# A change to a kernel

A Trainium2 kernel in raw Bass. Each change is traced through the code before it is run; then its result is given, and at the end why.

## The inputs

The reference program's inputs, by name, type and shape:

~~~text
L0_attn_x: float32 [2, 2048, 256]
L0_attn_W_in: float32 [256, 1024]
L0_attn_conv_w: float32 [4, 1, 512]
L0_attn_conv_b: float32 [512]
L0_attn_W_x: float32 [512, 96]
L0_attn_W_dt: float32 [64, 512]
L0_attn_b_dt: float32 [512]
L0_attn_A_log: float32 [512, 16]
L0_attn_D: float32 [512]
L0_attn_W_out: float32 [512, 256]
L0_ffn_gate_w: float32 [15, 256]
L0_ffn_fc1_w: float32 [15, 512, 256]
L0_ffn_fc1_b: float32 [15, 512]
L0_ffn_geglu_mult: float32 [15, 256]
L0_ffn_fc2_w: float32 [15, 256, 256]
L0_ffn_fc2_b: float32 [15, 256]
L0_ffn_s_fc1_w: float32 [1024, 256]
L0_ffn_s_fc1_b: float32 [1024]
L0_ffn_s_geglu_mult: float32 [512]
L0_ffn_s_fc2_w: float32 [256, 512]
L0_ffn_s_fc2_b: float32 [256]
~~~

## The kernel

This version passes the check below. Parts that the changes do not touch are left out, as marked.

~~~python
import concourse.bass as bass
from concourse import mybir
from contextlib import ExitStack
def mamba_moe_block(nc, x, w_in, conv_w, conv_b, w_x, w_dt, b_dt, a_log, d_skip, w_out, gate_w,
                    packs, fc2_b, ident_in, tri_in, prio_in, restart_in, tiles_in, out):
    fp32 = mybir.dt.float32
    u32 = mybir.dt.uint32
    ALU = mybir.AluOpType
    ACT = mybir.ActivationFunctionType
    AX = mybir.AxisListType
    P = 128
    B, L, DM = x.shape
    KM = DM // P
    ND = w_out.shape[1]
    DIN = ND * P
    R = w_dt.shape[0]
    N = a_log.shape[1] // ND
    XD = w_x.shape[2]
    TAPS = conv_w.shape[2]
    HALO = TAPS - 1
    TC = 512
    NT = TC // P
    CPB = L // TC
    NC = B * CPB
    TT = NC * NT
    E = gate_w.shape[2]
    TOPK = 3
    NF = 2
    F = NF * P
    W1, B1, W2, MU = 0, KM * 2 * F, KM * 2 * F + 2 * NF, KM * 2 * F + 2 * NF + NF * DM
    PACK = MU + NF
    ST = 256
    NST = ST // P
    NS = 2
    NG = N // NS
    DAR = 4
    SLOT_TILES = NC * NG
    MAXT = B * L // ST
    assert packs.shape[2] == PACK and packs.shape[0] == E + 2 and NG % 2 == 0 and NC % 2 == 0
    assert SLOT_TILES >= (TOPK * B * L + E * (ST - 1)) // ST
    xf = x.rearrange("b (t p) d -> p (b t) d", p=P)
    xc = x.rearrange("b (c t p) d -> (b c) p t d", p=P, t=NT)
    outc = out.rearrange("b (c t p) d -> (b c) p t d", p=P, t=NT)
    def dram(name, shape):
        return nc.dram_tensor(name, shape, fp32, kind="Internal").ap()
    bc_dram = dram("bc_rows", [2, 2, N, TC])
    xnT_dram = dram("xn_transposed", [NC, P, KM * TC])
    part = dram("partial_sums", [NC, P, NT * DM])
    x_slots = dram("slot_inputs", [(SLOT_TILES + 3) * ST, DM])
    y_slots = dram("slot_outputs", [(SLOT_TILES + 2) * ST, DM])
    xsl = x_slots.rearrange("(g t p) d -> g p t d", p=P, t=NST)
    ysl = y_slots.rearrange("(g t p) d -> g p t d", p=P, t=NST)
    ctx = ExitStack()
    with ctx:
        def sb(name, shape, dt=fp32):
            return ctx.enter_context(nc.sbuf_tensor(name, shape, dt))
        def pb(name):
            return ctx.enter_context(nc.psum_tensor(name, [P, 512], fp32))
        def sem(name):
            return ctx.enter_context(nc.semaphore(name))
        ident = sb("ident", [P, P])
        tri = sb("tri", [P, P])
        ones = sb("ones", [P, P])
        prio = sb("prio", [P, TT * E])
        restart = sb("restart", [P, E * TT])
        tiles = sb("tiles", [P, SLOT_TILES])
        win = sb("win", [P, KM, 2 * DIN])
        wx = sb("wx", [P, ND, XD])
# ... lines 69 to 82 left out
        cv, u, delta, du = (region[:, i * ND * TC:(i + 1) * ND * TC].rearrange("p (d t) -> p d t", d=ND)
                            for i in range(4))
        gy = [region[:, i * TOPK * NT * DM:(i + 1) * TOPK * NT * DM].rearrange("p (k d) -> p k d", d=DM)
              for i in range(2)]
        scanbuf = sb("scanbuf", [P, (8 + DAR - 2) * NS * TC])
        tables = [scanbuf[:, i * TT * E:(i + 1) * TT * E] for i in range(14)]
        def group(i):
            return scanbuf[:, i * NS * TC:(i + 1) * NS * TC].rearrange("p (n t) -> p n t", n=NS)
        dBu, h, hC = [group(0), group(1)], [group(2), group(3)], [group(4), group(5)]
        dA = [group(6 + i) for i in range(DAR)]
        gated = scanbuf[:, 4 * ND * TC:5 * ND * TC].rearrange("p (d t) -> p d t", d=ND)
        spe, spw, spt, spl = (scanbuf[:, i * ND * TC:(i + 1) * ND * TC].rearrange("p (d t) -> p d t", d=ND)
                              for i in range(4))
# ... lines 96 to 105 left out
        rb = sb("rb", [P, TT])
        top = sb("top", [P, TOPK, TT])
        comb = sb("comb", [P, TT * (E + 1)])
        cnt = sb("cnt", [P, E])
        one_e = sb("one_e", [P, E])
        incl = sb("incl", [P, E])
        base = sb("base", [P, E])
        big = sb("big", [P, SLOT_TILES * E])
        tef = sb("tef", [P, SLOT_TILES])
        te = sb("te", [P, SLOT_TILES], u32)
        slot = sb("slot", [P, NC * TOPK * NT], u32)
        wk = sb("wk", [P, NC * TOPK * NT])
        ix = [sb(f"ix{i}", [P, TOPK * NT], u32) for i in range(4)]
        xa = sb("xa", [P, 2, NT, DM])
        xnT = [sb(f"xnT{i}", [P, KM, TC]) for i in range(2)]
# ... lines 121 to 129 left out
        act = [sb(f"act{i}", [P, NF, TC]) for i in range(2)]
        xs = [sb(f"xs{i}", [P, NST, DM]) for i in range(2)]
        xsT = [sb(f"xsT{i}", [P, KM, ST]) for i in range(2)]
        ys = [sb(f"ys{i}", [P, NST, DM]) for i in range(2)]
# ... lines 134 to 139 left out
        s_am = sem("decay_exponentiated")
        s_init = sem("constants_set")
        s_made = sem("constants_made")
        s_xq = [sem(f"x_quarter_{i}") for i in range(4)]
# ... lines 144 to 161 left out
        s_ix = sem("indices_copied")
        s_sc = [sem(f"rows_scattered_{i}") for i in range(4)]
        s_xt = [sem(f"xnT_loaded_{i}") for i in range(2)]
        s_xa = [sem(f"sums_loaded_{i}") for i in range(2)]
        s_xst = sem("sums_stored")
        s_ws = sem("shared_weights_loaded")
        s_ws2 = sem("shared_fc2_scaled")
# ... lines 169 to 172 left out
        s_oc = sem("shared_out_added")
# ... lines 174 to 180 left out
        s_cv = sem("conv_ready")
        s_halo = sem("halo_kept")
        s_u = sem("u_ready")
        s_xd = sem("xdbl_ready")
# ... lines 185 to 200 left out
        s_h = sem("h_ready")
        s_st = sem("state_kept")
        s_hC = sem("hC_ready")
        s_ns = sem("y_accumulated")
        s_yg = sem("y_gated")
        s_co = sem("chunk_out_ready")
        s_coc = sem("chunk_out_added")
        s_mw = [sem(f"expert_fc1_weights_{i}") for i in range(2)]
        s_mv = [sem(f"expert_fc2_weights_{i}") for i in range(2)]
        s_mx = [sem(f"slot_rows_{i}") for i in range(2)]
        s_mw2 = sem("expert_fc2_scaled")
        s_mT = sem("slot_rows_transposed")
        s_mTc = sem("slot_rowsT_copied")
        s_mf = sem("expert_fc1_ready")
        s_mg = sem("expert_gelu_ready")
        s_ma = sem("expert_product_ready")
        s_m2 = sem("expert_fc2_ready")
        s_my = sem("slot_out_copied")
        s_mys = [sem(f"slot_out_stored_{i}") for i in range(2)]
        s_gy = [sem(f"rows_gathered_{i}") for i in range(2)]
        s_ga = sem("gathered_added")
        s_gv = sem("gathered_steps")
        ROWS = (SLOT_TILES + 3) * ST // P
        RZ = 8
        CR = 2 * ND
        HS = 1
        H2, H4 = 2, 4
        NCONST = 14 * 16
        INIT = 4
        VFRONT = 2
        VCONV = ND * (TAPS - 1)
        fc1_banks = (*fh, po)
        def dtbank(d):
            return y[(d + 2) % 4]
        def ybank(j):
            return (fh[1], fh[2], y[0], y[1], fh[1], fh[2], y[2], y[3])[j]
        def by_tile(t):
            return t[:, :].rearrange("p (t e) -> p t e", e=E)
        def over_e(r):
            return r.unsqueeze(2).to_broadcast([P, TT, E])
        def plain(eng):
            eng.sem_inc(s_mark, 1)
        def pairs(eng):
            plain(eng)
            with eng.Fori(0, NC // 2) as i:
                for q in range(2):
                    yield i * 2 + q, q, i
        def later_pairs(eng):
            plain(eng)
            with eng.Fori(0, NC // 2 - 1) as i:
                for q in range(2):
                    yield i * 2 + (2 + q), q, i + 1
        def fours(eng):
            plain(eng)
            with eng.Fori(0, NC // 4) as i:
                for j in range(4):
                    yield i * 4 + j, j, i
        def chunks(eng):
            plain(eng)
            with eng.Fori(0, B) as b:
                for cc in range(CPB):
                    yield b * CPB + cc, cc, b
        def groups(eng, c):
            plain(eng)
            with eng.Fori(0, NG // 2) as i:
                for q in range(2):
                    yield i * 2 + q, c * NG + i * 2 + q, q, c * (NG // 2) + i
        block = ctx.enter_context(nc.Block())
        @block.sync
        def _(sp):
# ... lines 271 to 290 left out
            def load_sums(src, c, parity):
                sp.dma_start(xa[:, parity, :, :], src[bass.ds(c, 1)]
                             .rearrange("a p t d -> (a p) t d")).then_inc(s_xa[parity], 16)
            def store_sums(dst, c, parity, stored):
                sp.dma_start(dst[bass.ds(c, 1)].rearrange("a p t d -> (a p) t d"), xa[:, parity, :, :])\
                    .then_inc(s_xst, 16)
                sp.wait_ge(s_xst, stored * 16)
                plain(sp)
            def load_xnT(c, parity):
                sp.dma_start(xnT[parity][:, :, :], xnT_dram[bass.ds(c, 1)]
                             .rearrange("a p (k t) -> (a p) k t", k=KM)).then_inc(s_xt[parity], 16)
            partc = part.rearrange("c p (t d) -> c p t d", d=DM)
            for q in range(2):
                sp.wait_ge(s_xts[q], NC * 8 + HS)
            sp.wait_ge(s_lgf, NC + CR)
            for q in range(2):
                load_sums(xc, q, q)
                load_xnT(q, q)
            plain(sp)
            with sp.Fori(0, NC // 2 - 1) as turn:
                for q in range(2):
                    c = turn * 2 + q
                    sp.wait_ge(s_oc, (c + 1) * 4 + H4)
                    store_sums(partc, c, q, c + 1)
                    load_sums(xc, c + 2, q)
                    load_xnT(c + 2, q)
            for q in range(2):
                sp.wait_ge(s_oc, (NC - 2 + q + 1) * 4 + H4)
                store_sums(partc, NC - 2 + q, q, NC - 2 + q + 1)
                if q == 0:
                    load_sums(partc, 0, 0)
                    load_xnT(0, 0)
            for j in range(4):
                sp.wait_ge(s_sc[j], NC * TOPK * NT * 4)
            sp.dma_start(xs[0][:, :, :], xsl[2]).then_inc(s_mx[0], 16)
            for c, cc, b in chunks(sp):
                sp.wait_ge(s_xdc, c + 1)
                sp.dma_start(bc_dram[cc % 2].rearrange("s n t -> (s n) t"), xdb[R:XD, :]).then_inc(s_bcd, 16)
                sp.wait_ge(s_bcd, (c + 1) * 16 + HS)
                for n, g, q, pair in groups(sp, c):
                    sp.wait_ge(s_h, (g - 1) * ND + CR)
                    sp.wait_ge(s_hC, (g - 1) * ND + CR)
                    for k, t in enumerate((Bb, Cb)):
                        sp.dma_start(t[q], bc_dram[cc % 2, k, bass.ds(n * NS, NS), :].partition_broadcast(P))\
                            .then_inc(s_bcl[q], 16)
                    sp.wait_ge(s_ma, g - 1 + H2)
                    plain(sp)
                    e = sp.value_load(te[0:1, bass.ds(g, 1)], min_val=0, max_val=E - 1)
                    weights = packs[bass.ds(e, 1)].rearrange("a p w -> (a p) w")
                    sp.dma_start(wp[q][:, 0:W2], weights[:, 0:W2]).then_inc(s_mw[q], 16)
                    sp.wait_ge(s_mT, g + HS)
                    sp.dma_start(xs[1 - q][:, :, :], xsl[bass.ds(g + 3, 1)].rearrange("a p t d -> (a p) t d"))\
                        .then_inc(s_mx[1 - q], 16)
                    sp.wait_ge(s_m2, g + CR)
                    sp.dma_start(wp[q][:, W2:PACK], weights[:, W2:PACK]).then_inc(s_mv[q], 16)
                following = c + 1 if cc < CPB - 1 else b * (-CPB) + CPB
                load_xnT(following, 1 - cc % 2)
                if cc > 0:
                    sp.wait_ge(s_coc, c * 4 + 2 + HS)
                    store_sums(partc, c - 1, 1 - cc % 2, c + NC)
                load_sums(partc, following, 1 - cc % 2)
                if cc == CPB - 1:
                    sp.wait_ge(s_coc, (c + 1) * 4 + HS)
                    store_sums(partc, c, cc % 2, c + 1 + NC)
            load_sums(partc, 1, 1)
            plain(sp)
            with sp.Fori(0, NC // 2 - 1) as turn:
                for q in range(2):
                    c = turn * 2 + q
                    sp.wait_ge(s_ga, c + 1 + CR)
                    plain(sp)
                    store_sums(outc, c, q, c + 1 + 2 * NC)
                    load_sums(partc, c + 2, q)
            for q in range(2):
                sp.wait_ge(s_ga, NC - 2 + q + 1 + CR)
                store_sums(outc, NC - 2 + q, q, 3 * NC - 1 + q)
            sp.wait_ge(s_xt[0], (NC + 1) * 16)
        @block.tensor
        def _(pe):
            pe.wait_ge(s_const0, 32)
            def logits(c, j):
                pe.wait_ge(s_xnT, (c + 1) * KM + CR)
                for t in range(NT):
                    for m in range(KM):
                        mm = pe.matmul(po[:, bass.ds(c * (NT * E) + t * E, E)], xnT[j % 2][:, m, t * P:(t + 1) * P],
                                       gw[:, m, :], start=(m == 0), stop=(m == KM - 1))
                mm.then_inc(s_lgf, 1)
            for c, j, turn in fours(pe):
                pe.wait_ge(s_stage[j], (turn + 1) * 16)
                pe.wait_ge(s_xnT, (c - 1) * KM + CR)
# ... lines 381 to 389 left out
            def rank():
                pe.wait_ge(s_init, INIT)
                pe.wait_ge(s_mask, 1)
                pe.wait_ge(s_oc, 4 + H4)
                pe.matmul(y[2][:, 0:TT * E], tri[:, :], tables[3], start=True, stop=True).then_inc(s_rank, 1)
                pe.matmul(y[3][:, 0:TT * E], ones[:, :], tables[3], start=True, stop=True).then_inc(s_rank, 1)
            def shared(c, q, turn, with_ranks=False):
                for i in range(2):
# ... lines 398 to 402 left out
                    for k, ft in enumerate((NF, NF + 1, 0, 1)):
                        pe.wait_ge(s_g if k < NF else s_a, (w - 1) * NF + k % NF + 1 + H2)
                        for m in range(KM):
                            mm = pe.matmul(fc1_banks[k][:, :], w1[i][:, m, ft * P:(ft + 1) * P], xnT[q][:, m, :],
                                           start=(m == 0), stop=(m == KM - 1))
                        mm.then_inc(s_f1, 1)
                for i in range(2):
                    if with_ranks and i == 1:
                        pe.wait_ge(s_rkc, 1)
                    pe.wait_ge(s_a, (c * 2 + i + 1) * NF + H2)
                    for half in range(2):
                        pe.wait_ge(s_oc, c * 4 + i * 2 + half - 3 + H4)
# ... lines 415 to 427 left out
            def state_sum(d, k):
                pe.wait_ge(s_hC, k + 1 + CR)
                for i in range(NS):
                    mm = pe.matmul(y[d][:, :], ident[:, :], hC[d % 2][:, i, :], start=False, stop=False,
                                   skip_group_check=True)
                mm.then_inc(s_ns, 1)
            pe.wait_ge(s_made, 1 + ND)
            def turn_rows(i, arrived):
                pe.wait_ge(s_mx[i], arrived)
                for t in range(NST):
                    for m in range(KM):
                        mm = pe.transpose(fh[0][:, m * ST + t * P:m * ST + (t + 1) * P],
                                          xs[i][:, t, m * P:(m + 1) * P], ident[:, :])
                mm.then_inc(s_mT, 1)
            def expert_in(i, bank, first):
                for f in range(NF):
                    ft = first + f
                    for m in range(KM):
                        mm = pe.matmul(fh[bank][:, f * ST:(f + 1) * ST], w1[i][:, m, ft * P:(ft + 1) * P],
                                       xsT[i][:, m, :], start=(m == 0), stop=(m == KM - 1))
                mm.then_inc(s_mf, 1)
            def expert_out(i):
                for t in range(NST):
                    for f in range(NF):
                        mm = pe.matmul(po[:, t * DM:(t + 1) * DM], act[i][:, f, t * P:(t + 1) * P], w2[i][:, f, :],
                                       start=(f == 0), stop=(f == NF - 1))
                mm.then_inc(s_m2, 1)
            def project(c):
                pe.wait_ge(s_yg, (c + 1) * ND + H4)
                for half in range(2):
                    for t in range(2):
                        tok = (half * 2 + t) * P
                        for d in range(ND):
                            mm = pe.matmul(fh[1 + half][:, t * DM:(t + 1) * DM], gated[:, d, tok:tok + P], wout[:, d, :],
                                           start=(d == 0), stop=(d == ND - 1))
                    mm.then_inc(s_co, 1)
            pe.wait_ge(s_oc, NC * 4 + H4)
            turn_rows(0, 16)
            for c, cc, b in chunks(pe):
                pe.wait_ge(s_xt[cc % 2], (b * (CPB // 2) + (cc // 2 + 1 + NC // 2)) * 16)
                pe.wait_ge(s_ma, c * NG + H2)
                def in_project(j, former):
                    if former is not None:
                        pe.wait_ge(s_ipc, c * 2 * ND + former + 1)
                    for m in range(KM):
                        mm = pe.matmul(ybank(j)[:, :], win[:, m, j * P:(j + 1) * P], xnT[cc % 2][:, m, :],
                                       start=(m == 0), stop=(m == KM - 1))
                    mm.then_inc(s_ip, 1)
                if cc == 0:
                    pe.wait_ge(s_coc, c * 4 + HS)
                in_project(0, None)
                in_project(1, None)
                pe.wait_ge(s_yg, c * ND - 2 + H4)
                in_project(2, None)
                in_project(3, None)
                in_project(4, 0)
                in_project(5, 1)
                pe.wait_ge(s_yg, c * ND + H4)
                in_project(6, None)
                in_project(7, None)
                pe.wait_ge(s_ipc, (c + 1) * 2 * ND)
                for d in range(ND):
                    pe.wait_ge(s_u, c * ND + d + 1)
                    mm = pe.matmul(y[0][0:XD, :], wx[:, d, :], u[:, d, :], start=(d == 0), stop=(d == ND - 1))
# ... lines 492 to 494 left out
                    mm = pe.transpose(y[1][0:E + 1, t * P:(t + 1) * P], combc[:, t, :], ident[:, :])
                mm.then_inc(s_ct, 1)
                pe.wait_ge(s_xdc, c + 1)
                for d in range(ND):
                    if d == ND - 1:
                        pe.wait_ge(s_ctc, c + 1 + HS)
                    pe.matmul(dtbank(d)[:, :], wdt[:, d * P:(d + 1) * P], xdb[0:R, :],
                              start=True, stop=True).then_inc(s_dt, 1)
                for half in range(2):
                    for t in range(2):
                        tok = (half * 2 + t) * P
                        mm = pe.matmul(fh[1 + half][:, t * DM:(t + 1) * DM], combT[:, tok:tok + P], b2[:, :],
                                       start=True, stop=True)
                    mm.then_inc(s_co, 1)
                pe.wait_ge(s_coc, c * 4 + 2 - (2 if cc > 0 else 0) + HS)
                if cc > 0:
                    project(c - 1)
                pe.wait_ge(s_spz, (c + 1) * ND)
                for d in range(ND):
                    pe.matmul(y[d][:, :], dskip[:, d, :], u[:, d, :], start=True, stop=False,
                              skip_group_check=True)
                pe.wait_ge(s_coc, c * 4 + 2 + HS)
                for n, g, q, pair in groups(pe, c):
                    k = g * ND
                    pe.wait_ge(s_mTc, g + 1)
                    pe.wait_ge(s_mw[q], (pair + 1) * 16)
                    pe.wait_ge(s_ma, g + H2)
                    expert_in(q, 1, NF)
                    turn_rows(1 - q, (pair + 1 + q) * 16)
                    state_sum(0, k)
                    expert_in(q, 2, 0)
                    state_sum(1, k + 1)
                    pe.wait_ge(s_mw2, g + HS)
                    pe.wait_ge(s_my, g + 1 + HS)
                    expert_out(1 - q)
                    state_sum(2, k + 2)
                    state_sum(3, k + 3)
                if cc == CPB - 1:
                    pe.wait_ge(s_ma, (c + 1) * NG + H2)
                    project(c)
            pe.wait_ge(s_my, SLOT_TILES + 1 + HS)
            pe.wait_ge(s_mw2, SLOT_TILES + HS)
            expert_out(1)
        @block.scalar
        def _(sa):
            sa.wait_ge(s_var, 1)
            sa.activation(dev[:, :], var[:, :], ACT.Sqrt).then_inc(s_sd, 1)
            sa.wait_ge(s_init, INIT)
            slots_by_p = x_slots.rearrange("(p r) d -> p r d", p=P)
            def zero_fill(first, rows):
                sa.dma_start(slots_by_p[:, bass.ds(first, rows), :], zero[:, :].unsqueeze(1).to_broadcast([P, rows, DM]))\
                    .then_inc(s_zf, 16)
            for c, q, turn in pairs(sa):
                sa.wait_ge(s_T, c + 1 + CR)
                sa.wait_ge(s_lgf, c - 1 + CR)
                sa.wait_ge(s_xts[q], turn * 16 + HS)
                for m in range(KM):
                    sa.activation(xnT[q][:, m, :], y[2 * q + m][:, :], ACT.Copy).then_inc(s_xnT, 1)
# ... lines 553 to 571 left out
            def copy_rowsT(i, g):
                sa.wait_ge(s_mT, g + 1 + HS)
                sa.activation(xsT[i][:, :, :], fh[0][:, :].rearrange("p (k s) -> p k s", k=KM), ACT.Copy)\
                    .then_inc(s_mTc, 1)
            def store_slots(g, q, turn):
                sa.wait_ge(s_m2, g + CR)
                sa.wait_ge(s_mys[q], turn * 16 + HS)
                sa.activation(ys[q][:, :, :], po[:, :].rearrange("p (t d) -> p t d", d=DM), ACT.Copy)\
                    .then_inc(s_my, 1)
                sa.wait_ge(s_my, g + 1 + HS)
                sa.dma_start(ysl[bass.ds(g, 1)].rearrange("a p t d -> (a p) t d"), ys[q][:, :, :])\
                    .then_inc(s_mys[q], 16)
            sa.wait_ge(s_made, 1 + ND)
            sa.wait_ge(s_oc, NC * 4 + H4)
            for c, cc, b in chunks(sa):
                sa.wait_ge(s_halo, c + HS)
                def take(j):
                    sa.wait_ge(s_ip, c * 2 * ND + j + 1)
                    if j < ND:
                        i = sa.activation(xr[:, j, HALO:], ybank(j)[:, :], ACT.Copy)
                    else:
                        i = sa.activation(sres[:, j - ND, :], ybank(j)[:, :], ACT.Silu)
                    i.then_inc(s_ipc, 1)
                def conv_silu(d):
                    sa.wait_ge(s_cv, c * ND + d + 1)
                    sa.activation(u[:, d, :], cv[:, d, :], ACT.Silu).then_inc(s_u, 1)
# ... lines 598 to 607 left out
                sa.wait_ge(s_xd, c + 1)
                sa.wait_ge(s_bcd, c * 16 + HS)
                sa.activation(xdb[:, :], y[0][0:XD, :], ACT.Copy).then_inc(s_xdc, 1)
                sa.wait_ge(s_ct, c + 1)
                sa.activation(combT[:, :], y[1][0:E + 1, :], ACT.Copy).then_inc(s_ctc, 1)
                for d in range(ND):
                    sa.wait_ge(s_dt, c * ND + d + 1)
                    sa.activation(spe[:, d, :], dtbank(d)[:, :], ACT.Abs, bias=bdt[:, d:d + 1]).then_inc(s_spa, 1)
                for d in range(ND):
                    sa.wait_ge(s_spa, c * ND + d + 1)
                    sa.activation(spe[:, d, :], spe[:, d, :], ACT.Exp, scale=-1.0).then_inc(s_spe, 1)
                for d in range(ND):
                    sa.wait_ge(s_spw, c * ND + d + 1)
                    sa.activation(spl[:, d, :], spw[:, d, :], ACT.Ln).then_inc(s_spl, 1)
                if cc > 0:
                    sa.wait_ge(s_co, c * 4 + 2 + HS)
                sa.wait_ge(s_dl, (c + 1) * ND)
                def decay(d, g, n):
                    sa.wait_ge(s_h, g * ND + d - (DAR - 1) + CR)
                    for i in range(NS):
                        e = sa.activation(dA[d % DAR][:, i, :], delta[:, d, :], ACT.Exp,
                                          scale=am[:, bass.ds(n * NS + (d * N + i), 1)])
                    e.then_inc(s_dA, 1)
                for n, g, q, pair in groups(sa, c):
                    copy_rowsT(q, g)
                    decay(0, g, n)
                    decay(1, g, n)
                    decay(2, g, n)
                    store_slots(g, q, pair)
                    decay(3, g, n)
                    sa.wait_ge(s_mf, g * 2 + 1)
                    sa.wait_ge(s_m2, g + CR)
                    for f in range(NF):
                        e = sa.activation(act[q][:, f, 0:ST], fh[1][:, f * ST:(f + 1) * ST], ACT.Gelu,
                                          bias=wp[q][:, B1 + NF + f:B1 + NF + f + 1])
                    e.then_inc(s_mg, 1)
            for i in range(2):
                store_slots(SLOT_TILES + i, i, SLOT_TILES // 2)
        @block.gpsimd
        def _(gp):
            gp.memset(zero[:, :], 0.0).then_inc(s_init, 1)
            gp.memset(ones[:, :], 1.0).then_inc(s_init, 1)
            gp.memset(one_e[:, :], 1.0).then_inc(s_init, 1)
            gp.memset(comb[:, :], 1.0).then_inc(s_init, 1)
            for q in (s_T, s_xnT, s_lgf, s_ga, s_h, s_hC, s_ns, s_m2):
                gp.sem_inc(q, CR)
            for q in (s_g, s_a, s_ma):
                gp.sem_inc(q, H2)
            for q in (s_oc, s_yg):
                gp.sem_inc(q, H4)
            for q in (s_halo, s_bcd, s_st, s_coc, s_ctc, s_mT, s_mw2, s_my, s_co):
                gp.sem_inc(q, HS)
            for q in (*s_xts, *s_mys):
                gp.sem_inc(q, HS)
            def indices(c, q, use):
                gp.tensor_copy(ix[q][:, :], slot[:, bass.ds(c * (TOPK * NT), TOPK * NT)]).then_inc(s_ix, 1)
                gp.wait_ge(s_ix, use + 1)
            gp.wait_ge(s_slot, 2)
            gp.wait_ge(s_zf, (NC + 1) * 16)
            gp.wait_ge(s_T, NC + CR)
            plain(gp)
            with gp.Fori(0, NC // 4) as turn:
# ... lines 670 to 676 left out
                for j in range(4):
                    gp.wait_ge(s_st2[j], (turn + 1) * 16)
                    plain(gp)
                    for k in range(TOPK * NT):
                        gp.indirect_dma_start(x_slots[:, :], bass.IndirectOffsetOnAxis(ix[j][:, k:k + 1], 0),
                                              stage[j][:, k % NT, :], None).then_inc(s_sc[j], 16)
                for j in range(4):
                    gp.wait_ge(s_sc[j], (turn + 1) * (TOPK * NT * 16))
                plain(gp)
            for c, cc, b in chunks(gp):
                for d in range(2):
                    gp.wait_ge(s_spz, c * ND + d + 1)
                    gp.wait_ge(s_spt, c * ND + d + 1)
                    gp.tensor_tensor(spt[:, d, :], delta[:, d, :], spt[:, d, :], ALU.subtract).then_inc(s_spr, 1)
                for d in range(2):
                    gp.wait_ge(s_dl, c * ND + d + 1)
                    gp.tensor_tensor(du[:, d, :], delta[:, d, :], u[:, d, :], ALU.mult).then_inc(s_dup, 1)
                for n, g, q, pair in groups(gp, c):
                    gp.wait_ge(s_bcl[q], (pair + 1) * 32)
                    for d in range(ND):
                        k = g * ND + d
                        gp.wait_ge(s_h, k + 1 + CR)
                        gp.wait_ge(s_ns, k - 1 + CR)
                        gp.tensor_tensor(hC[d % 2], h[d % 2], Cb[q], ALU.mult).then_inc(s_hC, 1)
            gp.wait_ge(s_mys[0], (SLOT_TILES // 2 + 1) * 16 + HS)
            gp.wait_ge(s_mys[1], (SLOT_TILES // 2 + 1) * 16 + HS)
            gp.wait_ge(s_coc, NC * 4 + HS)
            for c, q, turn in pairs(gp):
                gp.wait_ge(s_ga, c - 1 + CR)
                plain(gp)
                indices(c, q, c + NC)
                plain(gp)
                for j in range(TOPK * NT):
                    gp.indirect_dma_start(gy[q][:, j, :], None, y_slots[:, :],
                                          bass.IndirectOffsetOnAxis(ix[q][:, j:j + 1], 0)).then_inc(s_gy[q], 16)
        @block.vector
        def _(dv):
            class Steps:
                before, steps = 0, 0
                def done(self, ins):
                    ins.then_inc(s_v, 1)
                    self.steps += 1
                def settle(self):
                    dv.wait_ge(s_v, self.before + self.steps)
                def chain(self, ins):
                    self.done(ins)
                    self.settle()
# ... lines 724 to 755 left out
            def scale_w2(i, inc_sem):
                for f in range(NF):
                    m = dv.tensor_scalar(w2[i][:, f, :], w2[i][:, f, :], wp[i][:, MU + f:MU + f + 1], None, ALU.mult)
                m.then_inc(inc_sem, 1)
            for i in range(2):
                scale_w2(i, s_ws2)
            sc, lg, sm, mask = (by_tile(tables[i]) for i in range(4))
            oh = [by_tile(tables[4 + k]) for k in range(TOPK)]
            eq, tot, inc, exc, pos = (tables[7 + i] for i in range(5))
            pr = by_tile(prio)
            def choose(k):
                left = sm if k else sc
                fr.chain(dv.tensor_reduce(top[:, k, :], left, AX.X, ALU.max))
                fr.chain(dv.tensor_tensor(by_tile(eq), left, over_e(top[:, k, :]), ALU.is_equal))
                fr.chain(dv.tensor_tensor(by_tile(eq), by_tile(eq), pr, ALU.mult))
                fr.chain(dv.tensor_reduce(rb[:, :], by_tile(eq), AX.X, ALU.max))
                fr.chain(dv.tensor_tensor(oh[k], by_tile(eq), over_e(rb[:, :]), ALU.is_equal))
                fr.chain(dv.scalar_tensor_tensor(out=tables[2], in0=tables[4 + k], scalar=-2.0,
                                                 in1=tables[2] if k else tables[0], op0=ALU.mult, op1=ALU.add))
            def multiply(c, i):
                for f in range(NF):
                    w = c * 2 + i
                    dv.wait_ge(s_f1, w * 2 * NF + NF + f + 1)
                    dv.wait_ge(s_g, w * NF + f + 1 + H2)
                    a = act[i][:, f, :]
                    dv.scalar_tensor_tensor(out=a, in0=fc1_banks[NF + f][:, :], scalar=wp[i][:, B1 + f:B1 + f + 1],
                                            in1=a, op0=ALU.add, op1=ALU.mult).then_inc(s_a, 1)
            def add_shared(c, q, turn, i):
                dv.wait_ge(s_xa[q], (turn + 1) * 16)
                for k in (2 * i, 2 * i + 1):
                    dv.wait_ge(s_o, c * 4 + k + 1)
                    dv.wait_ge(s_oc, c * 4 + k + H4)
                    half = k % 2
                    rows = xa[:, q, 2 * half:2 * half + 2, :]
                    dv.tensor_tensor(rows, rows, y[k][:, :].rearrange("p (t d) -> p t d", d=DM), ALU.add)\
                        .then_inc(s_oc, 1)
# ... lines 792 to 810 left out
            fr.chain(dv.reciprocal(rb[:, :], ra[:, :]))
            wk4 = wk[:, :].rearrange("p (c k t) -> p k c t", k=TOPK, t=NT)
            for k in range(TOPK):
                fr.done(dv.tensor_tensor(wk4[:, k], top[:, k, :].rearrange("p (c t) -> p c t", t=NT),
                                         rb[:, :].rearrange("p (c t) -> p c t", t=NT), ALU.mult))
# ... lines 816 to 841 left out
            add_shared(1, 1, 0, 0)
            slot4 = slot[:, :].rearrange("p (c k t) -> p k c t", k=TOPK, t=NT)
            for k in range(TOPK):
                fr.chain(dv.tensor_tensor(by_tile(eq), by_tile(pos), oh[k], ALU.mult))
                fr.chain(dv.tensor_reduce(ra[:, :], by_tile(eq), AX.X, ALU.add))
# ... lines 847 to 849 left out
            big3 = big[:, :].rearrange("p (g e) -> p g e", e=E)
            fr.chain(dv.tensor_tensor(big3, tiles[:, :].unsqueeze(2).to_broadcast([P, SLOT_TILES, E]),
                                      incl[:, :].unsqueeze(1).to_broadcast([P, SLOT_TILES, E]), ALU.is_ge))
            fr.chain(dv.tensor_reduce(tef[:, :], big3, AX.X, ALU.add))
            dv.tensor_scalar(te[:, :], tef[:, :], float(E - 1), None, ALU.min).then_inc(s_slot, 1)
# ... lines 855 to 861 left out
            def drive(d, g, q):
                dv.tensor_tensor(dBu[d % 2], du[:, d:d + 1, :].to_broadcast([P, NS, TC]), Bb[q], ALU.mult)\
                    .then_inc(s_dBu, 1)
            def scan(d, g, n):
                k = g * ND + d
                dv.wait_ge(s_dBu, k + 1)
                dv.wait_ge(s_dA, k + 1)
                dv.wait_ge(s_hC, k - 1 + CR)
                for i in range(NS):
                    at = bass.ds(n * NS + (d * N + i), 1)
                    hs = dv.tensor_tensor_scan(h[d % 2][:, i, :], dA[d % DAR][:, i, :], dBu[d % 2][:, i, :],
                                               state[:, at], ALU.mult, ALU.add)
                hs.then_inc(s_h, 1)
            def keep(d, g, n):
                dv.wait_ge(s_h, g * ND + d + 1 + CR)
                plain(dv)
                dv.tensor_copy(state[:, bass.ds(n * NS + d * N, NS)], h[d % 2][:, :, TC - 1]).then_inc(s_st, 1)
            def add_out(q, k, before):
                dv.wait_ge(s_co, before + 1 + HS)
                dv.wait_ge(s_coc, before + HS)
                half = k % 2
                rows = xa[:, q, 2 * half:2 * half + 2, :]
                dv.tensor_tensor(rows, rows, fh[1 + half][:, :].rearrange("p (t d) -> p t d", d=DM), ALU.add)\
                    .then_inc(s_coc, 1)
            before = fr.steps
            for j in range(4):
                dv.wait_ge(s_sc[j], NC * TOPK * NT * 4)
            for c, cc, b in chunks(dv):
                fr.before, fr.steps = before + c * (VFRONT + VCONV), 0
                dv.wait_ge(s_ctc, c + HS)
                plain(dv)
                dv.tensor_copy(combc[:, :, :], comb[:, bass.ds(c * (NT * (E + 1)), NT * (E + 1))]
                               .rearrange("p (t e) -> p t e", e=E + 1)).then_inc(s_cc, 1)
                if cc == 0:
                    dv.memset(xr[:, :, 0:HALO], 0.0).then_inc(s_zero, 1)
                    dv.memset(state[:, :], 0.0).then_inc(s_zero, 1)
                    dv.wait_ge(s_zero, (b + 1) * 2)
                for pair in range(0, ND, 2):
                    for d in (pair, pair + 1):
                        dv.wait_ge(s_ipc, c * 2 * ND + d + 1)
                        fr.done(dv.tensor_scalar(cv[:, d, :], xr[:, d, 0:TC], cw[:, d, 0:1], cb[:, d:d + 1],
                                                 ALU.mult, ALU.add))
                    for k in range(1, TAPS):
                        for d in (pair, pair + 1):
                            dv.wait_ge(s_v, fr.before + fr.steps - 1 + (d - pair if k == TAPS - 1 else 0))
                            s = dv.scalar_tensor_tensor(out=cv[:, d, :], in0=xr[:, d, k:k + TC],
                                                        scalar=cw[:, d, k:k + 1], in1=cv[:, d, :], op0=ALU.mult,
                                                        op1=ALU.add)
                            if k < TAPS - 1:
                                fr.done(s)
                            else:
                                s.then_inc(s_cv, 1)
                dv.wait_ge(s_cv, (c + 1) * ND)
                dv.tensor_copy(xr[:, :, 0:HALO], xr[:, :, TC:TC + HALO]).then_inc(s_halo, 1)
                for d in range(ND):
                    dv.wait_ge(s_spa, c * ND + d + 1)
                    dv.tensor_scalar(delta[:, d, :], dtbank(d)[:, :], bdt[:, d:d + 1], 0.0, ALU.add, ALU.max)\
                        .then_inc(s_spz, 1)
                dv.wait_ge(s_xa[cc % 2], (b * (CPB // 2) + (cc // 2 + 1 + NC // 2)) * 16)
                for k in range(2):
                    add_out(cc % 2, k, c * 4 - (2 if cc > 0 else 0) + k)
                for d in range(ND):
                    dv.wait_ge(s_spe, c * ND + d + 1)
                    dv.tensor_scalar(spw[:, d, :], spe[:, d, :], 1.0, None, ALU.add).then_inc(s_spw, 1)
                for d in range(ND):
                    dv.wait_ge(s_spw, c * ND + d + 1)
                    dv.scalar_tensor_tensor(out=spt[:, d, :], in0=spw[:, d, :], scalar=-1.0,
                                            in1=spe[:, d, :], op0=ALU.add, op1=ALU.subtract).then_inc(s_spt, 1)
                dv.wait_ge(s_spz, (c + 1) * ND)
                for d in range(2, ND):
                    dv.wait_ge(s_spt, c * ND + d + 1)
                    fr.done(dv.tensor_tensor(spt[:, d, :], delta[:, d, :], spt[:, d, :], ALU.subtract))
                for d in range(ND):
                    if d < 2:
                        dv.wait_ge(s_spr, c * 2 + d + 1)
                    else:
                        dv.wait_ge(s_v, fr.before + fr.steps - (ND - 1) + d)
                    dv.wait_ge(s_spl, c * ND + d + 1)
                    dv.tensor_tensor(delta[:, d, :], spt[:, d, :], spl[:, d, :], ALU.add).then_inc(s_dl, 1)
                for d in range(2, ND):
                    dv.wait_ge(s_dl, c * ND + d + 1)
                    dv.tensor_tensor(du[:, d, :], delta[:, d, :], u[:, d, :], ALU.mult).then_inc(s_du, 1)
                if cc > 0:
                    for k in range(2, 4):
                        add_out((cc - 1) % 2, k, c * 4 + k - 2)
                assert fr.steps == VFRONT + VCONV, fr.steps
                dv.wait_ge(s_du, (c + 1) * 2)
                dv.wait_ge(s_dup, (c + 1) * 2)
                dv.wait_ge(s_st, c * NG * ND + HS)
                for n, g, q, pair in groups(dv, c):
                    dv.wait_ge(s_bcl[q], (pair + 1) * 32)
                    drive(0, g, q)
                    drive(1, g, q)
                    scan(0, g, n)
                    dv.wait_ge(s_h, g * ND + 1 + CR)
                    drive(2, g, q)
                    keep(0, g, n)
                    scan(1, g, n)
                    dv.wait_ge(s_h, g * ND + 2 + CR)
# ... lines 961 to 965 left out
                    keep(2, g, n)
                    scan(3, g, n)
                    dv.wait_ge(s_mf, (g + 1) * 2)
                    dv.wait_ge(s_mg, g + 1)
                    for f in range(NF):
                        a = act[q][:, f, 0:ST]
                        m = dv.scalar_tensor_tensor(out=a, in0=fh[2][:, f * ST:(f + 1) * ST],
                                                    scalar=wp[q][:, B1 + f:B1 + f + 1], in1=a, op0=ALU.add,
                                                    op1=ALU.mult)
                    m.then_inc(s_ma, 1)
                    keep(3, g, n)
                for d in range(ND):
                    dv.wait_ge(s_ns, (c + 1) * NG * ND - (ND - 1) + d + CR)
                    dv.tensor_tensor(gated[:, d, :], sres[:, d, :], y[d][:, :], ALU.mult).then_inc(s_yg, 1)
                if cc == CPB - 1:
                    for k in range(2, 4):
                        add_out(cc % 2, k, c * 4 + k)
            for c, q, turn in pairs(dv):
                dv.wait_ge(s_xa[q], (turn + (1 + NC)) * 16)
                dv.wait_ge(s_gy[q], (turn + 1) * (TOPK * NT * 16))
                for k in range(TOPK):
                    if k:
                        dv.wait_ge(s_gv, c * ((TOPK - 1) * NT) + k * NT)
                    for t in range(NT):
                        row = xa[:, q, t, :]
                        m = dv.scalar_tensor_tensor(out=row, in0=gy[q][:, k * NT + t, :],
                                                    scalar=wk[:, bass.ds(c * (TOPK * NT) + k * NT + t, 1)], in1=row,
                                                    op0=ALU.mult, op1=ALU.add)
                        if k < TOPK - 1:
                            m.then_inc(s_gv, 1)
                        elif t == NT - 1:
                            m.then_inc(s_ga, 1)
def kernel(**inputs):
# ... lines 999 to 1003 left out
    P = 128
    E = a["ffn_gate_w"].shape[0]
    DM = a["attn_x"].shape[2]
    F = a["ffn_fc2_w"].shape[2]
    FS = a["ffn_s_fc2_w"].shape[1]
    def parts(m):
        return _np.ascontiguousarray(_np.swapaxes(m.reshape(m.shape[0] // P, P, *m.shape[1:]), 0, 1))
    def half(m, lo, axis=0):
        return _np.take(m, range(lo, lo + F), axis=axis)
# ... lines 1013 to 1022 left out
    def columns(vectors):
        v = _np.stack(vectors)
        return _np.ascontiguousarray(v.reshape(-1, P).T)
    def pack(w1, w2, b, m):
        return _np.concatenate([parts(_np.ascontiguousarray(w1.T)).reshape(P, -1),
                                columns([b]), parts(_np.ascontiguousarray(w2.T)).reshape(P, -1), columns([m])], 1)
    T = a["attn_x"].shape[0] * a["attn_x"].shape[1] // P
    restart = _np.ones((P, E, T), _np.float32)
    restart[:, :, 0] = 0
    data = {
# ... lines 1033 to 1041 left out
        "prio": _np.tile(_np.arange(E, 0, -1, dtype=_np.float32), (P, T)),
        "restart": restart.reshape(P, -1), "tiles": _np.tile(_np.arange(64, dtype=_np.float32), (P, 1)),
# ... lines 1044 to 1046 left out
    for name, v in data.items():
        v = _np.ascontiguousarray(v)
        arrays[f"in_{name}"] = v
        args.append(nc.dram_tensor(f"in_{name}", v.shape, _mybir.dt.from_np(v.dtype), kind="ExternalInput").ap())
    args.append(nc.dram_tensor("out", a["attn_x"].shape, _mybir.dt.float32, kind="ExternalOutput").ap())
# ... lines 1052 to 1055 left out
~~~

## The check

Each version is built for the chip and then run in the instruction-level simulator with its race detector on. The run must end, and the outputs must be finite and agree with the reference within bounds. A version can fail by a data race, a semaphore race, a deadlock, NaN or inf, wrong values, a read of memory that it has not written, or a refusal by the build. The simulator fills memory that was never written with NaN and refuses most reads of bytes that still belong to an earlier tile.

## Change 1, to the kernel above

~~~diff
--- before.py
+++ after.py
@@ -45,7 +45,7 @@
         return nc.dram_tensor(name, shape, fp32, kind="Internal").ap()
     bc_dram = dram("bc_rows", [2, 2, N, TC])
     xnT_dram = dram("xn_transposed", [NC, P, KM * TC])
-    part = dram("partial_sums", [NC, P, NT * DM])
+    part = dram("partial_sums", [NC + 1, P, NT * DM])
     x_slots = dram("slot_inputs", [(SLOT_TILES + 3) * ST, DM])
     y_slots = dram("slot_outputs", [(SLOT_TILES + 2) * ST, DM])
     xsl = x_slots.rearrange("(g t p) d -> g p t d", p=P, t=NST)
@@ -226,7 +226,7 @@
         HS = 1
         H2, H4 = 2, 4
         NCONST = 14 * 16
-        INIT = 4
+        INIT = 5
         VFRONT = 2
         VCONV = ND * (TAPS - 1)
         fc1_banks = (*fh, po)
@@ -315,14 +315,15 @@
                     load_sums(xc, c + 2, q)
                     load_xnT(c + 2, q)
             for q in range(2):
+                if q == 1:
+                    for j in range(4):
+                        sp.wait_ge(s_sc[j], NC * TOPK * NT * 4)
+                    sp.dma_start(xs[0][:, :, :], xsl[2]).then_inc(s_mx[0], 16)
                 sp.wait_ge(s_oc, (NC - 2 + q + 1) * 4 + H4)
                 store_sums(partc, NC - 2 + q, q, NC - 2 + q + 1)
                 if q == 0:
                     load_sums(partc, 0, 0)
                     load_xnT(0, 0)
-            for j in range(4):
-                sp.wait_ge(s_sc[j], NC * TOPK * NT * 4)
-            sp.dma_start(xs[0][:, :, :], xsl[2]).then_inc(s_mx[0], 16)
             for c, cc, b in chunks(sp):
                 sp.wait_ge(s_xdc, c + 1)
                 sp.dma_start(bc_dram[cc % 2].rearrange("s n t -> (s n) t"), xdb[R:XD, :]).then_inc(s_bcd, 16)
@@ -345,13 +346,12 @@
                     sp.dma_start(wp[q][:, W2:PACK], weights[:, W2:PACK]).then_inc(s_mv[q], 16)
                 following = c + 1 if cc < CPB - 1 else b * (-CPB) + CPB
                 load_xnT(following, 1 - cc % 2)
-                if cc > 0:
-                    sp.wait_ge(s_coc, c * 4 + 2 + HS)
-                    store_sums(partc, c - 1, 1 - cc % 2, c + NC)
+                sp.wait_ge(s_coc, (c + 1) * 4 + HS)
+                former = c - 1 if cc > 0 else b * (-(CPB + 1)) + NC
+                store_sums(partc, former, 1 - cc % 2, c + 1 + NC)
                 load_sums(partc, following, 1 - cc % 2)
-                if cc == CPB - 1:
-                    sp.wait_ge(s_coc, (c + 1) * 4 + HS)
-                    store_sums(partc, c, cc % 2, c + 1 + NC)
+            sp.wait_ge(s_coc, NC * 4 + 2 + HS)
+            store_sums(partc, NC - 1, 1, 2 * NC + 1)
             load_sums(partc, 1, 1)
             plain(sp)
             with sp.Fori(0, NC // 2 - 1) as turn:
@@ -359,11 +359,11 @@
                     c = turn * 2 + q
                     sp.wait_ge(s_ga, c + 1 + CR)
                     plain(sp)
-                    store_sums(outc, c, q, c + 1 + 2 * NC)
+                    store_sums(outc, c, q, c + 2 + 2 * NC)
                     load_sums(partc, c + 2, q)
             for q in range(2):
                 sp.wait_ge(s_ga, NC - 2 + q + 1 + CR)
-                store_sums(outc, NC - 2 + q, q, 3 * NC - 1 + q)
+                store_sums(outc, NC - 2 + q, q, 3 * NC + q)
             sp.wait_ge(s_xt[0], (NC + 1) * 16)
         @block.tensor
         def _(pe):
@@ -473,8 +473,6 @@
                         mm = pe.matmul(ybank(j)[:, :], win[:, m, j * P:(j + 1) * P], xnT[cc % 2][:, m, :],
                                        start=(m == 0), stop=(m == KM - 1))
                     mm.then_inc(s_ip, 1)
-                if cc == 0:
-                    pe.wait_ge(s_coc, c * 4 + HS)
                 in_project(0, None)
                 in_project(1, None)
                 pe.wait_ge(s_yg, c * ND - 2 + H4)
@@ -506,14 +504,13 @@
                         mm = pe.matmul(fh[1 + half][:, t * DM:(t + 1) * DM], combT[:, tok:tok + P], b2[:, :],
                                        start=True, stop=True)
                     mm.then_inc(s_co, 1)
-                pe.wait_ge(s_coc, c * 4 + 2 - (2 if cc > 0 else 0) + HS)
-                if cc > 0:
-                    project(c - 1)
+                pe.wait_ge(s_coc, c * 4 + 2 + HS)
+                project(c - 1)
                 pe.wait_ge(s_spz, (c + 1) * ND)
                 for d in range(ND):
                     pe.matmul(y[d][:, :], dskip[:, d, :], u[:, d, :], start=True, stop=False,
                               skip_group_check=True)
-                pe.wait_ge(s_coc, c * 4 + 2 + HS)
+                pe.wait_ge(s_coc, (c + 1) * 4 + HS)
                 for n, g, q, pair in groups(pe, c):
                     k = g * ND
                     pe.wait_ge(s_mTc, g + 1)
@@ -529,9 +526,8 @@
                     expert_out(1 - q)
                     state_sum(2, k + 2)
                     state_sum(3, k + 3)
-                if cc == CPB - 1:
-                    pe.wait_ge(s_ma, (c + 1) * NG + H2)
-                    project(c)
+            pe.wait_ge(s_ma, SLOT_TILES + H2)
+            project(NC - 1)
             pe.wait_ge(s_my, SLOT_TILES + 1 + HS)
             pe.wait_ge(s_mw2, SLOT_TILES + HS)
             expert_out(1)
@@ -619,8 +615,7 @@
                 for d in range(ND):
                     sa.wait_ge(s_spw, c * ND + d + 1)
                     sa.activation(spl[:, d, :], spw[:, d, :], ACT.Ln).then_inc(s_spl, 1)
-                if cc > 0:
-                    sa.wait_ge(s_co, c * 4 + 2 + HS)
+                sa.wait_ge(s_co, (c + 1) * 4 + HS)
                 sa.wait_ge(s_dl, (c + 1) * ND)
                 def decay(d, g, n):
                     sa.wait_ge(s_h, g * ND + d - (DAR - 1) + CR)
@@ -649,6 +644,7 @@
             gp.memset(ones[:, :], 1.0).then_inc(s_init, 1)
             gp.memset(one_e[:, :], 1.0).then_inc(s_init, 1)
             gp.memset(comb[:, :], 1.0).then_inc(s_init, 1)
+            gp.memset(gated, 0.0).then_inc(s_init, 1)
             for q in (s_T, s_xnT, s_lgf, s_ga, s_h, s_hC, s_ns, s_m2):
                 gp.sem_inc(q, CR)
             for q in (s_g, s_a, s_ma):
@@ -700,7 +696,7 @@
                         gp.tensor_tensor(hC[d % 2], h[d % 2], Cb[q], ALU.mult).then_inc(s_hC, 1)
             gp.wait_ge(s_mys[0], (SLOT_TILES // 2 + 1) * 16 + HS)
             gp.wait_ge(s_mys[1], (SLOT_TILES // 2 + 1) * 16 + HS)
-            gp.wait_ge(s_coc, NC * 4 + HS)
+            gp.wait_ge(s_coc, NC * 4 + 2 + HS)
             for c, q, turn in pairs(gp):
                 gp.wait_ge(s_ga, c - 1 + CR)
                 plain(gp)
@@ -893,6 +889,8 @@
                 dv.tensor_copy(combc[:, :, :], comb[:, bass.ds(c * (NT * (E + 1)), NT * (E + 1))]
                                .rearrange("p (t e) -> p t e", e=E + 1)).then_inc(s_cc, 1)
                 if cc == 0:
+                    dv.wait_ge(s_halo, c + HS)
+                    dv.wait_ge(s_st, c * (NG * ND) + HS)
                     dv.memset(xr[:, :, 0:HALO], 0.0).then_inc(s_zero, 1)
                     dv.memset(state[:, :], 0.0).then_inc(s_zero, 1)
                     dv.wait_ge(s_zero, (b + 1) * 2)
@@ -919,7 +917,7 @@
                         .then_inc(s_spz, 1)
                 dv.wait_ge(s_xa[cc % 2], (b * (CPB // 2) + (cc // 2 + 1 + NC // 2)) * 16)
                 for k in range(2):
-                    add_out(cc % 2, k, c * 4 - (2 if cc > 0 else 0) + k)
+                    add_out(cc % 2, k, c * 4 + k)
                 for d in range(ND):
                     dv.wait_ge(s_spe, c * ND + d + 1)
                     dv.tensor_scalar(spw[:, d, :], spe[:, d, :], 1.0, None, ALU.add).then_inc(s_spw, 1)
@@ -941,9 +939,9 @@
                 for d in range(2, ND):
                     dv.wait_ge(s_dl, c * ND + d + 1)
                     dv.tensor_tensor(du[:, d, :], delta[:, d, :], u[:, d, :], ALU.mult).then_inc(s_du, 1)
-                if cc > 0:
-                    for k in range(2, 4):
-                        add_out((cc - 1) % 2, k, c * 4 + k - 2)
+                dv.wait_ge(s_xst, NC * 16)
+                for k in range(2, 4):
+                    add_out(1 - cc % 2, k, c * 4 + k)
                 assert fr.steps == VFRONT + VCONV, fr.steps
                 dv.wait_ge(s_du, (c + 1) * 2)
                 dv.wait_ge(s_dup, (c + 1) * 2)
@@ -977,9 +975,8 @@
                 for d in range(ND):
                     dv.wait_ge(s_ns, (c + 1) * NG * ND - (ND - 1) + d + CR)
                     dv.tensor_tensor(gated[:, d, :], sres[:, d, :], y[d][:, :], ALU.mult).then_inc(s_yg, 1)
-                if cc == CPB - 1:
-                    for k in range(2, 4):
-                        add_out(cc % 2, k, c * 4 + k)
+            for k in range(2, 4):
+                add_out(1, k, NC * 4 + k - 2)
             for c, q, turn in pairs(dv):
                 dv.wait_ge(s_xa[q], (turn + (1 + NC)) * 16)
                 dv.wait_ge(s_gy[q], (turn + 1) * (TOPK * NT * 16))
~~~

### Trace

1. The hunks, in the diff's order.
 - `part` gains row NC in DRAM.
 - `INIT` goes from 4 to 5.
 - sync: the `s_sc` waits and the `xs[0]` load move before the last front store.
 - sync: each chunk makes one store, to row `former`, after `s_coc >= (c+1)*4+HS`. One store follows the loop, and the `s_xst` counts shift by one.
 - tensor: the `cc == 0` wait goes. `project(c - 1)` runs in every chunk with new `s_coc` values, and `project(NC-1)` moves behind the loop.
 - scalar: `s_co >= (c+1)*4+HS` in every chunk.
 - gpsimd: memset of `gated`; the final `s_coc` value rises by 2.
 - vector: waits on `s_halo` and `s_st` at cc = 0, new `add_out` bases, a wait on `s_xst`, and a final pair of `add_out`.

2. Sizes. `former = b*(-(CPB+1)) + NC` gives NC at b=0 and NC-CPB-1 at b=1. The old line `following = ... b * (-CPB) + CPB` only makes sense for B=2, so NC=2·CPB and the second value is CPB-1. With NC=8 and CPB=4 as the worked case (B=2 fixes the ratio), c=0 gives row 8, the new spare row, and c=4 gives row 3. Row 8 is never loaded. Both indices fit nine rows.

3. Where does `gated` lie? With ND=4 (`ybank` has eight entries for 2·ND), it is columns 8192 to 10240 of `scanbuf`, that is groups 8 and 9, or `dA[2]` and `dA[3]`. The tables end at 14·TT·E. `y[2][:, 0:TT * E]` holds TT·E to 512, so they end by 7168. The softplus buffers end at 8192. The early memset therefore touches no printed front buffer. Lines 96 to 105 could define another alias; that is not shown.

4. Is the zero in `gated` seen by the tensor engine? `rank()` waits `s_init, INIT`, now 5, and five memsets increment it. That precedes the chunk loop in tensor order. GpSimd may write SBUF. project(-1) waits `s_yg >= 0*ND+H4` = 4, met by the initial increment. Its result is 0 times `wout`. The `wout` load wait is unprinted, as is that of `win`, so no claim is made on it.

5. Can decay overwrite `gated` before project reads it? `s_co` starts at 1 and gains two from the bias matmuls and two from project per chunk. At c=0 scalar waits for 5, reached only after project's second half. At c=4 it waits for 21 = 1+5·4. Every `dA` write follows, so the deferral across the batch boundary keeps `gated` intact.

6. Banks fh[1] and fh[2], chunk c=0. The bias matmuls raise `s_co` to 3. `add_out(0, k, k)` for k=0,1 waits `s_co` 2 and 3 and raises `s_coc` to 3. Tensor waits `c*4+2+HS` = 3, then projects into both banks, `s_co` 5. `add_out(1, 2, 2)` waits `s_co` 4 and `s_coc` 3; k=3 waits 5 and 4; `s_coc` becomes 5. Tensor waits `(c+1)*4+HS` = 5 before `expert_in`. Each read is thus complete before the next write in the bank.

7. The removed `if cc == 0: s_coc >= c*4+HS` guarded `in_project(0)` after the boundary projection. At c=4 tensor has already waited for `s_coc` 17 before the groups of c=3, and no projection follows them now. The expert use of those banks is covered by `s_ma >= c*NG+H2`, which follows the gelu read through `s_mg`. This closes.

8. `xa[1]` at c=0 holds the front sums of chunk 7. Could the zero add collide with their store? Vector waits `s_xst >= NC*16` = 128, and sync issues the eighth front store after `s_oc` 36. The next load into `xa[1]` follows `s_coc` 5, the spare store and its completion. Since sync waits out every store before another, 128 means all eight landed, which meets the Trainium skill's DMA page on waiting for the full count. The same path orders this add behind `add_shared`'s own writes.

9. Middle trip c=4: `add_out(1, ...)` adds project(3) to `xa[1]`. Chunk 3 was loaded into `xa[1]` at the end of c=2, and sync stores it as row 3 at the end of c=4. Load counts for `xa[0]`: four in front, one for c=0, so c=2 sees 6 and c=4 sees 7. The wait at c=4 is 2+0+1+4 = 7, which matches.

10. Last trip c=7: row 6 is stored from `xa[0]`, then row 0 is loaded there as load 9. Tensor then waits `s_ma >= SLOT_TILES+H2`, and project(7) waits `s_yg` 32+4. `s_co` goes to 35; `add_out(1, k, NC*4+k-2)` waits 34 and 35, and 33 and 34 on `s_coc`. Sync waits 35, stores row 7, loads row 1 into `xa[1]` as load 9. The gathered phase wants `(0+1+8)*16`, nine loads, on both.

11. `s_xst` totals: 8 front, 8 chunk stores, 1 more: 17 = `2*NC+1`. The first output store waits 18 = `c+2+2*NC`, the last two 24 and 25 = `3*NC+q`. The counts agree. Row 0 was stored at c=1 and row 1 at c=2, both waited for before being loaded.

12. Does the moved `s_sc` wait make a cycle? The scatters need `s_slot`, `s_zf`, `s_T` and `s_st2`. Routing on vector needs only early `s_oc`, and the loads for chunks 6 and 7 were already issued in the Fori. The issue of `s_st2` is in lines left out; sync printed nothing after the old place that could issue it, and the only sync work now behind the wait is the store of row 7, which no scatter needs. `xs[0]` is first read by `turn_rows(0, 16)`, and its source is complete after `s_sc`.

13. Vector's new waits at cc=0: `s_halo` c+1 has c earlier copies plus one initial; `s_st` `c*NG*ND+1` has NG·ND keeps per chunk. At c=0 both are 1, the initial increment alone; at c=4 5 and 4·NG·ND+1, all but the initial one from earlier vector instructions. They order the memsets behind the halo copy and the last keep.

14. Cycle check in a chunk: vector waits on project, project on `add_out` k=0,1 and on `gated` of c-1, both earlier in vector order. Scalar's `s_co` wait stands after the logarithms that vector needs. GpSimd's final wait of 35 precedes only the gathers. No cycle appears.

15. Forecast. No fault was found. The riskiest access is the add into `xa[1]` at c=0, closed by `dv.wait_ge(s_xst, NC * 16)`; next is the read of zeroed `gated`, closed by `INIT = 5` and by the `s_co` wait before decay. What remains is an unseen alias of the tail of `scanbuf`, or the unseen `wout` wait. The version is expected to pass.

Verdict before the run: it passes the check (chance of passing: 87 in 100).

### Result

The version passed the check.

## Why change 1 passed

A near version failed with a data race:

~~~text
RaceCondition: Single-core race (core 0)
WRITE(xa) without proper synchronization with prior op READ(xa) that updates sums_stored to 128, but this WRITE only waited on sums_stored >= 112. The prior op is SDMA packets on HWDGE queue of SP (qSPDynamicHW) engines 0,1,2,3,4,5,6,7,8,9,10,11,12,13,14,15 (#56 on engine 0).
Prior Instruction I-229 :  SP DMACopy wait:S[shared_out_added]>=36 out=[dt.float32@partial_sums_set+917504:[[1024, 128], [1, 1024]]] in=[dt.float32@xa_set+1024:[[2048, 128], [1, 1024]]] queue=qSPDynamicHW mode=Copy oob_is_err=True cce_op=AluOpType.bypass single_packet=False ant_dge_precooked=True  update:S[sums_stored]+=16
[cut]
~~~

From that version to this one:

~~~diff
--- before.py
+++ after.py
@@ -890,4 +890,6 @@
                                .rearrange("p (t e) -> p t e", e=E + 1)).then_inc(s_cc, 1)
                 if cc == 0:
+                    dv.wait_ge(s_halo, c + HS)
+                    dv.wait_ge(s_st, c * (NG * ND) + HS)
                     dv.memset(xr[:, :, 0:HALO], 0.0).then_inc(s_zero, 1)
                     dv.memset(state[:, :], 0.0).then_inc(s_zero, 1)
@@ -938,4 +940,5 @@
                     dv.wait_ge(s_dl, c * ND + d + 1)
                     dv.tensor_tensor(du[:, d, :], delta[:, d, :], u[:, d, :], ALU.mult).then_inc(s_du, 1)
+                dv.wait_ge(s_xst, NC * 16)
                 for k in range(2, 4):
                     add_out(1 - cc % 2, k, c * 4 + k)
~~~

The weakest place is the new unconditional `add_out(1 - cc % 2, k, c * 4 + k)` at c=0. It rewrites `xa[1]`, which still holds the front sums of chunk 7, while sync stores that half to `part`.

The near version lacks `dv.wait_ge(s_xst, NC * 16)`. It also lacks the two waits before the memsets of `xr` and `state`, but the message names `xa` and `sums_stored`, which only the wait on `s_xst` concerns. Its message names the pair's prior side: I-229 waits `shared_out_added>=36`, reads at `xa_set+1024` and writes at `partial_sums_set+917504`. With rows of 2048 elements per partition and 131072 elements per chunk, that is `xa[1]` going to row 7, so NC=8. The unordered write had only `sums_stored >= 112`, seven stores. This likely reached vector through `s_xa[0]`, since `load_sums(partc, 0, 0)` is issued after the seventh store's wait. The added wait asks for 128, all eight. `store_sums` waits for each store before the next, so 128 has one meaning.

The original kernel had no such add at cc=0; its first chunk-loop write of `xa[1]`, at c=1, came after a reload issued behind that store.

The deciding rule comes from the message and the Trainium skill's DMA page: a DMA's semaphore orders a later write behind that DMA only at its full completion count. On a chip the near version would probably rewrite equal values, because `gated` is zero (not run).

The trace in hindsight. The forecast was right. Step 8 decided it: it asked whether the zero add collides with the store of chunk 7 and closed that with `s_xst >= NC*16` = 128. The message confirms NC=8 and that store. Recounted: nine loads per half of `xa`, 17 stores before the output phase, and final `s_co` and `s_coc` of 35 all hold. Step 12 rested on left-out lines for the issue of `s_st2`; steps 3, 4 and 15 left open an unseen alias of `scanbuf` and the `wout` load wait. The pass settles these for the simulator only.

To carry over. When deferred work is made unconditional, trace its dummy first trip: a write that adds only zero must still be ordered behind any store that is reading that buffer, for example by a wait on its full completion count.
